# A change to a kernel

A Trainium2 kernel in raw Bass. Each change is traced through the code before it is run; then its result is given, and at the end why.

## The kernel

This version passes the check below. Parts that the changes do not touch are left out, as marked.

~~~python
from contextlib import ExitStack
import concourse.bass as bass
from concourse import mybir
F32 = mybir.dt.float32
F16 = mybir.dt.float16
I32 = mybir.dt.int32
U32 = mybir.dt.uint32
ALU = mybir.AluOpType
ACT = mybir.ActivationFunctionType
# ... lines 10 to 16 stand in the diff
GROUP = 4
class Lane:
    def __init__(self, sem):
        self.sem, self.value = sem, 0
    def add(self, by):
        self.value += by
        return (self, self.value)
class Queue:
    def __init__(self, lane):
        self.steps, self.lane, self.seen = [], lane, {}
    def put(self, issue, after=(), lane=None, by=1):
        waits = []
        for other, value in after:
            if self.seen.get(id(other), 0) < value:
                self.seen[id(other)] = value
                waits.append((other.sem, value))
        lane = lane or self.lane
        self.steps.append((waits, issue, lane.sem, by))
        return lane.add(by)
    def dma(self, lane, out, in_, after=()):
        return self.put(lambda e: e.dma_start(out, in_), after, lane, 16)
    def wait(self, event):
        self.steps.append(([(event[0].sem, event[1])], None, None, 0))
    def run(self, engine):
        for waits, issue, sem, by in self.steps:
            for other, value in waits:
                engine.wait_ge(other, value)
            if issue is not None:
                issue(engine).then_inc(sem, by)
def gnn_moe_kernel(nc, x, src, dst, w_root, w_neigh, b_gnn, rw1, rb1, rw2, rb2,
                   ew1, eb1, ew2, eb2, ew3, eb3, out):
    N, D = x.shape
    E = src.shape[0]
    NE, _, HID = ew1.shape
    RH = rw1.shape[1]
    KD = D // P
    KH = HID // P
    NB = -(-N // P)
    LAST = N - (NB - 1) * P
    FULL, TAIL = divmod(E, P)
    T = FULL + (TAIL > 0)
    NT = (E + NB * (P - 1)) // P
    TJ = -(-NT // P)
    W1 = D + 2
    W2 = 2 * D
    CODE = 256
    with ExitStack() as ctx:
        def sb(name, shape, dt=F32):
            return ctx.enter_context(nc.sbuf_tensor(name, shape, dt))
        def lane(name):
            return Lane(ctx.enter_context(nc.semaphore(name)))
        xn_table = nc.dram_tensor("xn_table", [NB * P, D], F32, kind="Internal").ap()
        h_table = nc.dram_tensor("h_table", [NB * P, D], F32, kind="Internal").ap()
        edge_list = nc.dram_tensor("edge_list", [P * NT, 1], F32, kind="Internal").ap()
        block_of = nc.dram_tensor("block_of", [1, P * TJ], I32, kind="Internal").ap()
        node = sb("node", [P, NB, D])
        big = sb("big", [P, NB * W2])
        rank = big[:, 0:NB * T // 2 + 1].bitcast(F16)[:, 0:NB * T].rearrange("p (b t) -> p b t", b=NB)
# ... lines 75 to 81 stand in the diff
        place = edges[:, 3 * T:4 * T]
        scratch = big[:, NB * T // 2 + 1:]
        bucket_i = scratch[:, 0:T].bitcast(I32)
# ... lines 85 to 93 stand in the diff
        ones = sb("ones", [P, P])
        idx = sb("idx", [P, NT], U32)
        local = sb("local", [P, NT])
        totals = sb("totals", [P, NB])
        base = sb("base", [P, NB])
        small = sb("small", [P, 8, NB])
        small_i = sb("small_i", [P, 2, NB], I32)
        seg = sb("seg", [P, TJ])
        seg_k = sb("seg_k", [P, TJ])
        seg_i = sb("seg_i", [P, TJ], I32)
        offs = sb("offs", [1, P * TJ], I32)
        stats = sb("stats", [P, NB, 6])
        mv = sb("mv", [P, NB, 2])
        rstd = sb("rstd", [P, NB])
        nsc = sb("nsc", [P, 3, NB])
        deg = sb("deg", [P, NB])
        rden = sb("rden", [P, NB])
        wg = sb("wg", [P, 2 * KD, D])
        bg = sb("bg", [1, D])
        tmp = sb("tmp", [P, 2, 2 * D])
        lhs = sb("lhs", [P, 2, 2 * KD * P])
        ps = [ctx.enter_context(nc.psum_tensor(f"ps{i}", [P, 512], F32)) for i in range(8)]
        pe, dve, act, pool, sp = (Queue(lane(f"s_{n}")) for n in ("pe", "dve", "act", "pool", "sp"))
        m_src = dve.put(lambda e: e.memset(src_i[:, FULL:T], NB * P))
        m_dst = dve.put(lambda e: e.memset(dst_i[:, FULL:T], 0))
        l_edges = lane("l_edges")
        for t, a in ((src_i, src), (dst_i, dst)):
            got_edges = sp.dma(l_edges, t[:, 0:FULL], a[0:P * FULL].rearrange("(p t) -> p t", p=P))
# ... lines 122 to 131 left out
        got_wg = sp.dma(l_w, bg[:, :], b_gnn.rearrange("(a n) -> a n", a=1))
        c_iota = pool.put(lambda e: e.iota(iota[:, :], [[1, P]], base=0, channel_multiplier=0,
# ... lines 134 to 139 left out
        c_id = pool.put(lambda e: e.affine_select(out=ident[:, :], in_=ident[:, :], compare_op=ALU.not_equal,
# ... lines 141 to 178 left out
        for b in range(NB):
            v_h = dve.put(lambda e, b=b: e.tensor_scalar(hot_h[b % 2], bucket_h, float(b), None, ALU.is_equal),
                          after=[v_scan[NB - 1]])
            if b == 0:
                v_place = dve.put(lambda e: e.scalar_tensor_tensor(place, rank[:, 0, :], base[:, 0:1], hot_h[0],
                                                                   ALU.add, ALU.mult), after=[v_h, v_base])
                continue
            v_t = dve.put(lambda e, b=b: e.scalar_tensor_tensor(term, rank[:, b, :], base[:, b:b + 1], hot_h[b % 2],
                                                                ALU.add, ALU.mult), after=[v_h, v_place])
            v_place = dve.put(lambda e: e.tensor_tensor(place, place, term, ALU.add), after=[v_t])
        place_i = bucket_i
        part_i = scratch[:, 2 * T:3 * T].bitcast(I32)
# ... lines 191 to 193 left out
        addr = edges[:, 0:T].bitcast(U32)
        v_addr = dve.put(lambda e: e.scalar_tensor_tensor(addr, part_i, float(NT), place_i, ALU.mult, ALU.add),
                         after=[v])
        assert TJ * NB <= 4 * D and 5 * T <= NB * (W2 - T // 2) - NB
        seen = tmp[:, :, :].rearrange("p a n -> p (a n)")[:, 0:TJ * NB].rearrange("p (j b) -> p j b", b=NB)
        v = dve.put(lambda e: e.tensor_tensor(seen, end_f.unsqueeze(1).to_broadcast([P, TJ, NB]),
                                              seg_k[:, :].unsqueeze(2).to_broadcast([P, TJ, NB]), ALU.is_le),
                    after=[v_end, c_segk])
        v = dve.put(lambda e: e.tensor_reduce(seg[:, :], seen, AX_X, ALU.add), after=[v])
        v = dve.put(lambda e: e.tensor_scalar(seg[:, :], seg[:, :], float(NB - 1), None, ALU.min), after=[v])
        v_seg = dve.put(lambda e: e.tensor_scalar(seg_i[:, :], seg[:, :], float(W2), None, ALU.mult), after=[v])
        l_seg = lane("l_seg")
        seg_out = sp.dma(l_seg, block_of.rearrange("a (p j) -> p (a j)", p=P), seg_i[:, :], after=[v_seg])
        got_offs = sp.dma(l_seg, offs[:, :], block_of, after=[seg_out])
        l_scatter = lane("l_scatter")
        for t in range(T):
            n = P if t < FULL else TAIL
# ... lines 211 to 237 stand in the diff
        ci = edges[:, NT:2 * NT].bitcast(I32)
        cl = edges[:, 2 * NT:3 * NT].bitcast(I32)
        v = dve.put(lambda e: e.tensor_copy(ci, coded), after=[listed, v_place])
# ... lines 241 to 249 stand in the diff
                    off = e.value_load(offs[0:1, k:k + 1], min_val=0, max_val=(NB - 1) * W2)
                    block = acc[:, bass.ds(off, width)]
                    return e.tensor_tensor(block, ps[k % BANKS][:, 0:width], block, ALU.add)
# ... lines 253 to 351 stand in the diff
        r1 = carve([KD, RH]).rearrange("p (k n) -> p k n", k=KD)
# ... lines 353 to 517 stand in the diff
        @block.sync
        def _(e):
            sp.run(e)
        @block.tensor
        def _(e):
            pe.run(e)
        @block.vector
        def _(e):
            dve.run(e)
        @block.scalar
        def _(e):
            act.run(e)
        @block.gpsimd
        def _(e):
# ... lines 532 to 535 left out
def kernel(**inputs):
# ... lines 537 to 541 left out
    for name in _INS:
        a = np.ascontiguousarray(inputs[name])
        arrays[f"in_{name}"] = a
        args.append(nc.dram_tensor(f"in_{name}", a.shape, mybir.dt.from_np(a.dtype), kind="ExternalInput").ap())
    args.append(nc.dram_tensor("result", arrays["in_x"].shape, F32, kind="ExternalOutput").ap())
    gnn_moe_kernel(nc, *args)
    done = run_bass_kernel_spmd(nc, [arrays], core_ids=[0])
    return done.results[0]["result"]
~~~

## The check

Each version is built for the chip and then run in the instruction-level simulator with its race detector on. The run must end, and the outputs must be finite and agree with the reference within bounds. A version can fail by a data race, a semaphore race, a deadlock, NaN or inf, wrong values, a read of memory that it has not written, or a refusal by the build. The simulator fills memory that was never written with NaN and refuses most reads of bytes that still belong to an earlier tile. The race detector takes semaphore waits and drains, with what follows from them, as order. Queue order serves between TensorE's matmuls and transposes, except in the row-tile case below; on another engine it does not order a compute instruction's write after an earlier compute instruction's read, whatever the distance. It also counts as data races, when nothing orders them, two engines on one PSUM bank and 32-partition quadrant, reads included; two matmuls from different row tiles of one tiling mode into one bank and quadrant; and two Pool instructions in which different Q7 cores both read or both write the same 16 partitions, the cores being counted from each operand's start partition. A wait on an engine's compute instruction covers its earlier compute instructions. Most reads of SBUF or PSUM bytes last written under another tensor's name are refused, padding included.

## Change 1, to the kernel above

~~~diff
--- before.py
+++ after.py
@@ -10,7 +10,8 @@
 AX_X = mybir.AxisListType.X
 P = 128
 EPS = 1e-5
-RING = 6
+SQUARES = 6
+HOTS = 6
 BANKS = 4
 LAG = 2
 TOP_PAD = 8
@@ -75,7 +76,9 @@
         acc = big[:, :]
         xnT = big[:, 0:NB * D].rearrange("p (b k m) -> p b k m", b=NB, k=KD)
         spare = big[:, NB * D:]
-        edges = sb("edges", [P, 4 * T])
+        SLOTS = 24
+        arena = sb("arena", [P, SLOTS * W1 + 2 * D])
+        edges = arena[:, 0:4 * T]
         src_i = edges[:, 0:T].bitcast(I32)
         dst_i = edges[:, T:2 * T].bitcast(I32)
         code = edges[:, 2 * T:3 * T]
@@ -85,9 +88,9 @@
         bucket_h = scratch[:, T:2 * T].bitcast(F16)[:, 0:T]
         hot_h = [scratch[:, (2 + i) * T:(3 + i) * T].bitcast(F16)[:, 0:T] for i in range(2)]
         term = scratch[:, 4 * T:5 * T]
-        work = sb("work", [P, RING * W2])
-        rows = work[:, :].rearrange("p (r w) -> p r w", r=RING)
-        hot = sb("hot", [P, RING, P])
+        rows1 = arena[:, 0:SLOTS * W1].rearrange("p (r w) -> p r w", w=W1)
+        rows2 = arena[:, 0:SLOTS * D].rearrange("p (r w) -> p r w", w=D)
+        hot = sb("hot", [P, HOTS, P])
         iota = sb("iota", [P, P])
         ident = sb("ident", [P, P])
         below = sb("below", [P, P])
@@ -211,27 +214,48 @@
             scattered = pool.put(lambda e, t=t, n=n: e.indirect_dma_start(
                 out=edge_list, out_offset=bass.IndirectOffsetOnAxis(ap=addr[0:n, t:t + 1], axis=0),
                 in_=code[0:n, t:t + 1], in_offset=None), after=[v_addr, list_zeroed], lane=l_scatter, by=16)
-        def layer_norm_scales(stat_events):
-            var, root, quot = nsc[:, 0, :], nsc[:, 1, :], nsc[:, 2, :]
-            v0 = dve.put(lambda e: e.tensor_scalar(var, mv[:, :, 1], EPS, None, ALU.add), after=stat_events)
+        def layer_norm_scales(stat_events, b0=0, n=NB):
+            var, root, quot = (nsc[:, i, b0:b0 + n] for i in range(3))
+            v0 = dve.put(lambda e: e.tensor_scalar(var, mv[:, b0:b0 + n, 1], EPS, None, ALU.add), after=stat_events)
             a0 = act.put(lambda e: e.activation(root, var, ACT.Sqrt), after=[v0])
             v1 = dve.put(lambda e: e.reciprocal(quot, root), after=[a0])
             v1 = dve.put(lambda e: e.tensor_tensor(quot, quot, var, ALU.mult), after=[v1])
             v1 = dve.put(lambda e: e.tensor_tensor(root, root, quot, ALU.add), after=[v1])
             v1 = dve.put(lambda e: e.tensor_scalar(root, root, 0.5, None, ALU.mult), after=[v1])
-            return dve.put(lambda e: e.reciprocal(rstd[:, :], root), after=[v1])
+            return dve.put(lambda e: e.reciprocal(rstd[:, b0:b0 + n], root), after=[v1])
         stat = [dve.put(lambda e, b=b: e.bn_stats(stats[:, b, :], node[:, b, :]), after=[got_x]) for b in range(NB)]
         v = [dve.put(lambda e, b=b: e.bn_aggr(mv[:, b, :], stats[:, b, :]), after=[stat[b]]) for b in range(NB)]
         v_rstd = layer_norm_scales(v)
         l_tab = lane("l_tab")
         CH = 7
+        xn_at = {}
+        def root_product(b):
+            for j in range(KD):
+                pe.put(lambda e, b=b, j=j: e.matmul(ps[6 + b % 2][:, 0:D], lhs[:, b % 2, j * P:(j + 1) * P],
+                                                    wg[:, j, :], start=(j == 0), stop=False),
+                       after=[moved[b], got_wg] + ([r_at[b - 2]] if b >= 2 else []))
+            prod[b] = pe.put(lambda e, b=b: e.matmul(ps[6 + b % 2][:, 0:D], ones[0:1, :], bg[:, :],
+                                                     start=False, stop=True))
+            r_at[b] = act.put(lambda e, b=b: e.activation(node[:, b, :], ps[6 + b % 2][:, 0:D], ACT.Copy),
+                              after=[prod[b], xn_written])
         for b in range(NB):
-            v_xn = dve.put(lambda e, b=b: e.tensor_scalar(node[:, b, :], node[:, b, :], mv[:, b, 0:1], rstd[:, b:b + 1],
+            xn_at[b] = v_xn = dve.put(lambda e, b=b: e.tensor_scalar(node[:, b, :], node[:, b, :], mv[:, b, 0:1], rstd[:, b:b + 1],
                                                           ALU.subtract, ALU.mult), after=[v_rstd])
             if b % CH == CH - 1 or b == NB - 1:
                 b0 = b - b % CH
                 xn_written = sp.dma(l_tab, xn_table[b0 * P:(b + 1) * P, :].rearrange("(b p) d -> p b d", p=P),
                                     node[:, b0:b + 1, :], after=[v_xn])
+        turned, moved, prod, r_at = {}, {}, {}, {}
+        for b in range(NB):
+            for j in range(KD):
+                turned[b] = pe.put(lambda e, b=b, j=j: e.transpose(ps[4 + b % 2][:, j * P:(j + 1) * P],
+                                                                   node[:, b, j * P:(j + 1) * P], ident[:, :]),
+                                   after=[xn_at[b], c_id] + ([moved[b - 2]] if b >= 2 else []))
+            moved[b] = act.put(lambda e, b=b: e.activation(lhs[:, b % 2, 0:D], ps[4 + b % 2][:, 0:D], ACT.Copy),
+                               after=[turned[b]] + ([prod[b - 2]] if b >= 2 else []))
+            if b:
+                root_product(b - 1)
+        root_product(NB - 1)
         l_list = lane("l_list")
         coded = edges[:, 0:NT]
         listed = sp.dma(l_list, coded, list_rows, after=[scattered])
@@ -241,9 +265,10 @@
         dve.put(lambda e: e.tensor_scalar(cl, ci, CODE - 1, None, ALU.bitwise_and), after=[v])
         v_idx = dve.put(lambda e: e.tensor_scalar(idx[:, :], ci.bitcast(U32), 8, None, ALU.logical_shift_right))
         v_local = dve.put(lambda e: e.tensor_scalar(local[:, :], cl, -1.0, None, ALU.add), after=[v_idx])
-        l_row = [lane(f"l_row{i}") for i in range(RING)]
+        l_row = [lane(f"l_row{i}") for i in range(SLOTS)]
         def edge_pass(table, table_written, width, first, square):
             ready = dve.put(lambda e: e.memset(acc, 0.0), after=first + [scattered])
+            ring = SLOTS - SQUARES if square else SLOTS
             hot_at, got, squared, summed, added = {}, {}, {}, {}, {}
             def add(k):
                 def issue(e):
@@ -253,99 +278,124 @@
                 added[k] = dve.put(issue, after=[summed[k], added.get(k - 1, ready), got_offs])
             for k in range(NT + LAG):
                 if k < NT:
-                    free = [summed[k - RING]] if k >= RING else list(first)
-                    got[k] = pool.put(lambda e, k=k: e.indirect_dma_start(
-                        out=rows[:, k % RING, 0:D], out_offset=None, in_=table,
+                    def free(depth):
+                        return [summed[k - depth]] if k >= depth else list(first)
+                    slot, sq = k % ring, ring + k % SQUARES
+                    row = rows2[:, slot, :] if square else rows1[:, slot, 0:D]
+                    got[k] = pool.put(lambda e, k=k, row=row: e.indirect_dma_start(
+                        out=row, out_offset=None, in_=table,
                         in_offset=bass.IndirectOffsetOnAxis(ap=idx[:, k:k + 1], axis=0)),
-                        after=[v_idx, table_written] + free, lane=l_row[k % RING], by=16)
+                        after=[v_idx, table_written] + free(ring), lane=l_row[slot], by=16)
                     hot_at[k] = dve.put(lambda e, k=k: e.tensor_scalar(
-                        hot[:, k % RING, :], iota[:, :], local[:, k:k + 1], None, ALU.is_equal),
-                        after=[v_local, c_iota] + free)
+                        hot[:, k % HOTS, :], iota[:, :], local[:, k:k + 1], None, ALU.is_equal),
+                        after=[v_local, c_iota] + free(HOTS))
                     need = [got[k], hot_at[k]]
+                    moving, total = rows1[:, slot, :], ps[k % BANKS][:, 0:width]
                     if square:
-                        squared[k] = act.put(lambda e, k=k: e.activation(
-                            rows[:, k % RING, D:W2], rows[:, k % RING, 0:D], ACT.Square),
-                            after=[got[k]] + free)
+                        squared[k] = act.put(lambda e, row=row, sq=sq: e.activation(rows2[:, sq, :], row, ACT.Square),
+                                             after=[got[k]] + free(SQUARES))
                         need.append(squared[k])
+                        moving = rows2[:, slot:sq + 1:sq - slot, :]
+                        total = total.rearrange("p (a w) -> p a w", a=2)
                     need += [added[k - BANKS]] if k >= BANKS else list(first)
-                    summed[k] = pe.put(lambda e, k=k: e.matmul(
-                        ps[k % BANKS][:, 0:width], hot[:, k % RING, :], rows[:, k % RING, 0:width],
-                        start=True, stop=True), after=need)
+                    summed[k] = pe.put(lambda e, k=k, moving=moving, total=total: e.matmul(
+                        total, hot[:, k % HOTS, :], moving, start=True, stop=True), after=need)
                 if k >= LAG:
                     add(k - LAG)
             return added[NT - 1]
-        v_one = dve.put(lambda e: e.memset(rows[:, :, D:W1], 1.0), after=[v_addr, v_local])
-        sums1 = edge_pass(xn_table, xn_written, W1, [v_one], False)
+        v_one = dve.put(lambda e: e.memset(rows1[:, :, D:W1], 1.0), after=[v_addr, v_local])
+        sums1 = edge_pass(xn_table, xn_written, W1, [v_one, r_at[NB - 1]], False)
         by_block = acc.rearrange("p (b w) -> p b w", w=W2)
         v_deg = dve.put(lambda e: e.tensor_copy(deg[:, :], by_block[:, :, D]), after=[sums1])
         v = dve.put(lambda e: e.tensor_scalar(rden[:, :], deg[:, :], 1.0, None, ALU.max), after=[v_deg])
         v_rden = dve.put(lambda e: e.reciprocal(rden[:, :], rden[:, :]), after=[v])
-        turned, moved, prod, h_at, h_written = {}, {}, {}, {}, None
-        for b in range(NB):
-            v_mean = dve.put(lambda e, b=b: e.tensor_scalar(tmp[:, b % 2, 0:D], by_block[:, b, 0:D], rden[:, b:b + 1],
-                                                            None, ALU.mult),
-                             after=[v_rden] + ([turned[b - 2]] if b >= 2 else []))
-            for j in range(2 * KD):
-                a = node[:, b, j * P:(j + 1) * P] if j < KD else tmp[:, b % 2, (j - KD) * P:(j - KD + 1) * P]
-                turned[b] = pe.put(lambda e, b=b, j=j, a=a: e.transpose(ps[4 + b % 2][:, j * P:(j + 1) * P], a,
-                                                                        ident[:, :]),
-                                   after=[v_mean, c_id] + ([moved[b - 2]] if b >= 2 else []))
-            moved[b] = act.put(lambda e, b=b: e.activation(lhs[:, b % 2, :], ps[4 + b % 2][:, :], ACT.Copy),
-                               after=[turned[b]] + ([prod[b - 2]] if b >= 2 else []))
-            for j in range(2 * KD):
-                pe.put(lambda e, b=b, j=j: e.matmul(ps[6 + b % 2][:, 0:D], lhs[:, b % 2, j * P:(j + 1) * P],
-                                                    wg[:, j, :], start=(j == 0), stop=False),
-                       after=[moved[b], got_wg] + ([h_at[b - 2]] if b >= 2 else []))
-            prod[b] = pe.put(lambda e, b=b: e.matmul(ps[6 + b % 2][:, 0:D], ones[0:1, :], bg[:, :],
-                                                     start=False, stop=True))
-            h_at[b] = dve.put(lambda e, b=b: e.tensor_scalar(node[:, b, :], ps[6 + b % 2][:, 0:D], 0.0, None, ALU.max),
-                              after=[prod[b]])
+        turned, moved, prod, h_at, v_mean, h_written = {}, {}, {}, {}, {}, None
+        HD = 3
+        mean = arena[:, 0:HD * D].rearrange("p (r d) -> p r d", d=D)
+        left = arena[:, HD * D:2 * HD * D].rearrange("p (r d) -> p r d", d=D)
+        pre = arena[:, 2 * HD * D:3 * HD * D].rearrange("p (r d) -> p r d", d=D)
+        def neighbour_product(b):
+            nonlocal h_written
+            for j in range(KD):
+                prod[b] = pe.put(lambda e, b=b, j=j: e.matmul(
+                    ps[HD + b % HD][:, 0:D], left[:, b % HD, j * P:(j + 1) * P], wg[:, KD + j, :],
+                    start=(j == 0), stop=(j == KD - 1)), after=[moved[b]] + ([h_at[b - HD]] if b >= HD else []))
+            v_pre = dve.put(lambda e, b=b: e.tensor_tensor(pre[:, b % HD, :], ps[HD + b % HD][:, 0:D],
+                                                           node[:, b, :], ALU.add),
+                            after=[prod[b], r_at[NB - 1]] + ([h_at[b - HD]] if b >= HD else []))
+            h_at[b] = act.put(lambda e, b=b: e.activation(node[:, b, :], pre[:, b % HD, :], ACT.Relu),
+                              after=[v_pre])
             if b % CH == CH - 1 or b == NB - 1:
                 b0 = b - b % CH
                 h_written = sp.dma(l_tab, h_table[b0 * P:(b + 1) * P, :].rearrange("(b p) d -> p b d", p=P),
                                    node[:, b0:b + 1, :], after=[h_at[b], xn_written])
-        sums2 = edge_pass(h_table, h_written, W2, [h_at[NB - 1], prod[NB - 1], turned[NB - 1]], True)
+        for b in range(NB + 1):
+            if b < NB:
+                v_mean[b] = dve.put(lambda e, b=b: e.tensor_scalar(
+                    mean[:, b % HD, :], by_block[:, b, 0:D], rden[:, b:b + 1], None, ALU.mult),
+                    after=[v_rden] + ([turned[b - HD]] if b >= HD else []))
+                for j in range(KD):
+                    turned[b] = pe.put(lambda e, b=b, j=j: e.transpose(
+                        ps[b % HD][:, j * P:(j + 1) * P], mean[:, b % HD, j * P:(j + 1) * P], ident[:, :]),
+                        after=[v_mean[b]] + ([moved[b - HD]] if b >= HD else [sums1]))
+                moved[b] = act.put(lambda e, b=b: e.activation(left[:, b % HD, :], ps[b % HD][:, 0:D], ACT.Copy),
+                                   after=[turned[b], sums1] + ([prod[b - HD]] if b >= HD else []))
+            if b:
+                neighbour_product(b - 1)
+        sums2 = edge_pass(h_table, h_written, W2, [h_at[NB - 1], prod[NB - 1]], True)
         sq = acc.rearrange("p (b w) -> p b w", w=W2)
+        XG = 7
         l_xr = [lane("l_xr0"), lane("l_xr1")]
-        XG = RING
-        xr = work[:, :].rearrange("p (h r d) -> p h r d", h=2, r=XG)
-        used = {}
-        x1_at, tanh_at = {}, {}
-        for b in range(NB):
-            g, r = divmod(b, XG)
-            if r == 0:
-                nb = min(XG, NB - b)
-                full = min(nb, NB - 1 - b)
-                wait_for = [sums2] + ([used[g - 2]] if g >= 2 else [])
+        xr = arena[:, 0:2 * XG * D].rearrange("p (h r d) -> p h r d", h=2, r=XG)
+        XD = 4
+        mid = arena[:, 2 * XG * D:2 * XG * D + 2 * XD * D].rearrange("p (r a d) -> p r a d", a=2, d=D)
+        used, x1_at, tanh_at, prod_at, got_xr, stat = {}, {}, {}, {}, {}, {}
+        def finish_x1(b):
+            g, i = divmod(b, XG)
+            hd, t1 = mid[:, b % XD, 0, :], mid[:, b % XD, 1, :]
+            v = dve.put(lambda e: e.tensor_tensor(t1, t1, sq[:, b, D:W2], ALU.add), after=[prod_at[b]])
+            tanh_at[b] = act.put(lambda e: e.activation(hd, t1, ACT.Tanh, scale=rden[:, b:b + 1]), after=[v])
+            if b:
+                add_x(b - 1)
+        def add_x(b):
+            g, i = divmod(b, XG)
+            used[g] = x1_at[b] = pool.put(lambda e: e.tensor_tensor(
+                node[:, b, :], mid[:, b % XD, 0, :], xr[:, g % 2, i, :], ALU.add),
+                after=[tanh_at[b], got_xr[g], prod_at[b]])
+            stat[b] = dve.put(lambda e: e.bn_stats(stats[:, b, :], node[:, b, :]), after=[x1_at[b]])
+        for g in range(-(-NB // XG)):
+            b, nb = g * XG, min(XG, NB - g * XG)
+            full = min(nb, NB - 1 - b)
+            def reload(g=g, b=b, nb=nb, full=full):
+                wait_for = [used[g - 2]] if g >= 2 else [sums2]
                 if full:
-                    got = sp.dma(l_xr[g % 2], xr[:, g % 2, 0:full, :],
-                                 x[b * P:(b + full) * P, :].rearrange("(b p) d -> p b d", p=P), after=wait_for)
+                    got_xr[g] = sp.dma(l_xr[g % 2], xr[:, g % 2, 0:full, :],
+                                       x[b * P:(b + full) * P, :].rearrange("(b p) d -> p b d", p=P), after=wait_for)
                 if full < nb:
-                    zr = dve.put(lambda e, g=g, full=full: e.memset(xr[:, g % 2, full, :], 0.0), after=wait_for)
-                    got = sp.dma(l_xr[g % 2], xr[0:LAST, g % 2, full, :], x[(NB - 1) * P:N, :], after=[zr])
-            hd, t1 = tmp[:, b % 2, 0:D], tmp[:, b % 2, D:2 * D]
-            a_hd = act.put(lambda e, b=b, hd=hd: e.activation(hd, node[:, b, :], ACT.Copy, scale=deg[:, b:b + 1]),
-                           after=[sums2, h_at[NB - 1]] + ([x1_at[b - 2]] if b >= 2 else []))
-            v = dve.put(lambda e, b=b, hd=hd, t1=t1: e.scalar_tensor_tensor(t1, sq[:, b, 0:D], -2.0, hd, ALU.mult, ALU.add),
-                        after=[a_hd])
-            v = dve.put(lambda e, b=b, t1=t1: e.tensor_tensor(t1, t1, node[:, b, :], ALU.mult), after=[v])
-            v = dve.put(lambda e, b=b, t1=t1: e.tensor_tensor(t1, t1, sq[:, b, D:W2], ALU.add), after=[v])
-            tanh_at[b] = act.put(lambda e, b=b, hd=hd, t1=t1: e.activation(hd, t1, ACT.Tanh, scale=rden[:, b:b + 1]),
-                                 after=[v])
-            x1_at[b] = dve.put(lambda e, b=b, g=g, r=r, hd=hd: e.tensor_tensor(node[:, b, :], hd, xr[:, g % 2, r, :],
-                                                                              ALU.add), after=[tanh_at[b], got])
-            used[g] = x1_at[b]
-            stat[b] = dve.put(lambda e, b=b: e.bn_stats(stats[:, b, :], node[:, b, :]), after=[x1_at[b]])
-        free = spare
+                    zr = pool.put(lambda e: e.memset(xr[:, g % 2, full, :], 0.0), after=wait_for)
+                    got_xr[g] = sp.dma(l_xr[g % 2], xr[0:LAST, g % 2, full, :], x[(NB - 1) * P:N, :], after=[zr])
+            reload()
+            for b in range(b, b + nb):
+                hd, t1 = mid[:, b % XD, 0, :], mid[:, b % XD, 1, :]
+                a_hd = act.put(lambda e, b=b, hd=hd: e.activation(hd, node[:, b, :], ACT.Copy, scale=deg[:, b:b + 1]),
+                               after=[sums2, h_at[NB - 1]] + ([x1_at[b - XD]] if b >= XD else []))
+                v = dve.put(lambda e, b=b, hd=hd, t1=t1: e.scalar_tensor_tensor(
+                    t1, sq[:, b, 0:D], -2.0, hd, ALU.mult, ALU.add),
+                    after=[a_hd] + ([tanh_at[b - XD]] if b >= XD else []))
+                p_ = pool.put(lambda e, b=b, t1=t1: e.tensor_tensor(t1, t1, node[:, b, :], ALU.mult), after=[v])
+                prod_at[b] = p_
+                if b >= 1:
+                    finish_x1(b - 1)
+        finish_x1(NB - 1)
+        add_x(NB - 1)
         at = 0
         def carve(shape):
             nonlocal at
             n = 1
-            for s in shape:
-                n *= s
-            got = free[:, at:at + n]
+            for d in shape:
+                n *= d
             at += n
-            return got
+            return big[:, at - n:at]
         e1 = carve([NE, KD, HID]).rearrange("p (e k n) -> p e k n", e=NE, k=KD)
         e2 = carve([NE, KH, HID]).rearrange("p (e k n) -> p e k n", e=NE, k=KH)
         e3 = carve([NE, KH, D]).rearrange("p (e k n) -> p e k n", e=NE, k=KH)
@@ -353,165 +403,201 @@
         r2 = carve([NE])
         NBR = 2 * NE * KH + 1
         bias_rows = carve([P])[0:NBR, :]
+        row_b2 = carve([NE])[0:1, :]
+        row_b3 = carve([D])[0:NE, :]
+        loaded = -(-at // W2)
         bias_cols = carve([NBR])
         b1 = bias_cols[:, 0:NE * KH].rearrange("p (e k) -> p e k", e=NE)
         b2 = bias_cols[:, NE * KH:2 * NE * KH].rearrange("p (e k) -> p e k", e=NE)
         br1 = bias_cols[:, 2 * NE * KH:NBR]
-        logits = carve([NB, TOP_PAD]).rearrange("p (b n) -> p b n", b=NB)
-        top = carve([NB, TOP_PAD]).rearrange("p (b n) -> p b n", b=NB)
-        top_i = carve([NB, TOP_PAD]).rearrange("p (b n) -> p b n", b=NB)
-        gate = carve([NB, TOP_PAD]).rearrange("p (b n) -> p b n", b=NB)
-        pick = carve([NB, TOP_PAD]).rearrange("p (b n) -> p b n", b=NB)
-        row_b2 = carve([NE])[0:1, :]
-        row_b3 = carve([D])[0:NE, :]
+        wide = [P, GROUP, TOP_PAD]
+        def carve_small():
+            return carve(wide[1:]).rearrange("p (b n) -> p b n", b=GROUP)
+        logits = carve_small()
+        top, top_i, pick = carve_small(), carve_small(), carve_small()
+        gates = [carve_small(), carve_small()]
+        scal = carve([8, GROUP]).rearrange("p (a b) -> p a b", a=8)
         gateT = carve([GROUP * P])
-        assert at <= NB * (W2 - D)
-        h1 = edges[:, 0:KH * GROUP * P].rearrange("p (k m) -> p k m", k=KH)
-        h2 = edges[:, KH * GROUP * P:2 * KH * GROUP * P].rearrange("p (k m) -> p k m", k=KH)
+        xnT = [carve([GROUP, KD, P]).rearrange("p (b k m) -> p b k m", b=GROUP, k=KD) for _ in range(2)]
+        rh = carve([GROUP * P])
+        h1 = carve([KH, GROUP * P]).rearrange("p (k m) -> p k m", k=KH)
+        h2 = carve([KH, GROUP * P]).rearrange("p (k m) -> p k m", k=KH)
+        xn = [carve([GROUP, D]).rearrange("p (b d) -> p b d", b=GROUP) for _ in range(2)]
+        assert at <= NB * W2
         done1 = x1_at[NB - 1]
         l_ew = lane("l_ew")
-        for k_out, a in ((e1, ew1), (e2, ew2), (e3, ew3)):
-            sp.dma(l_ew, k_out, a.rearrange("e (k p) n -> p e k n", p=P), after=[done1])
-        sp.dma(l_ew, r1, rw1.rearrange("(k p) n -> p k n", p=P))
+        clear = [x1_at[loaded]]
+        sp.dma(l_ew, r1, rw1.rearrange("(k p) n -> p k n", p=P), after=clear)
         sp.dma(l_ew, r2, rw2)
         sp.dma(l_ew, bias_rows[0:NE * KH, :], eb1.rearrange("e (k p) -> (e k) p", p=P))
         sp.dma(l_ew, bias_rows[NE * KH:2 * NE * KH, :], eb2.rearrange("e (k p) -> (e k) p", p=P))
         sp.dma(l_ew, bias_rows[2 * NE * KH:NBR, :], rb1.rearrange("(a n) -> a n", a=1))
         sp.dma(l_ew, row_b2, rb2.rearrange("(a n) -> a n", a=1))
-        got_ew = sp.dma(l_ew, row_b3, eb3)
+        sp.dma(l_ew, row_b3, eb3)
+        for k_out, a in ((e1, ew1), (e2, ew2), (e3, ew3)):
+            got_ew = sp.dma(l_ew, k_out, a.rearrange("e (k p) n -> p e k n", p=P))
         t_bias = pe.put(lambda e: e.transpose(ps[7][:, 0:NBR], bias_rows, ident[0:NBR, 0:NBR]),
-                        after=[got_ew, h_at[NB - 1]])
-        got_bias = act.put(lambda e: e.activation(bias_cols, ps[7][:, 0:NBR], ACT.Copy), after=[t_bias])
+                        after=[got_ew, sums2])
+        got_bias = act.put(lambda e: e.activation(bias_cols, ps[7][:, 0:NBR], ACT.Copy), after=[t_bias, done1])
         v_lpad = dve.put(lambda e: e.memset(logits, -1e30), after=[done1])
-        v = [dve.put(lambda e, b=b: e.bn_aggr(mv[:, b, :], stats[:, b, :]), after=[stat[b]]) for b in range(NB)]
-        v_rstd = layer_norm_scales(v)
-        turned2, moved2, rh_ps, rh_at, log_at, log_ps = {}, {}, {}, {}, {}, {}
         groups = [range(g, min(g + GROUP, NB)) for g in range(0, NB, GROUP)]
-        for g, blocks in enumerate(groups):
+        xn_at, turned, moved, rh_at, log_ps, gate_at, gate_read, pick_read, xnT_read, gts_read = ({} for _ in range(10))
+        def scales(g):
+            blocks = groups[g]
             b0, n = blocks[0], len(blocks)
             for b in blocks:
-                v_xn = dve.put(lambda e, b=b: e.tensor_scalar(tmp[:, b % 2, 0:D], node[:, b, :], mv[:, b, 0:1],
-                                                              rstd[:, b:b + 1], ALU.subtract, ALU.mult),
-                               after=[v_rstd, done1] + ([turned2[b - 2]] if b >= 2 else []))
+                v = dve.put(lambda e, b=b: e.bn_aggr(mv[:, b, :], stats[:, b, :]), after=[stat[b]])
+            v_rstd = layer_norm_scales([v], b0, n)
+            for i, b in enumerate(blocks):
+                xn_at[g] = dve.put(lambda e, i=i, b=b: e.tensor_scalar(
+                    xn[g % 2][:, i, :], node[:, b, :], mv[:, b, 0:1], rstd[:, b:b + 1], ALU.subtract, ALU.mult),
+                    after=[v_rstd, done1] + ([turned[g - 2]] if g >= 2 else []))
+        def turn(g):
+            for i in range(len(groups[g])):
+                half = ps[6][:, (i % 2) * D:(i % 2 + 1) * D]
                 for k in range(KD):
-                    turned2[b] = pe.put(lambda e, b=b, k=k: e.transpose(ps[b % 2][:, k * P:(k + 1) * P],
-                                                                       tmp[:, b % 2, k * P:(k + 1) * P], ident[:, :]),
-                                        after=[v_xn] + ([moved2[b - 2]] if b >= 2 else [sums2]))
-                moved2[b] = act.put(lambda e, b=b: e.activation(xnT[:, b, :, :].rearrange("p k m -> p (k m)"),
-                                                                ps[b % 2][:, 0:D], ACT.Copy),
-                                    after=[turned2[b], done1])
+                    turned[g] = pe.put(lambda e, i=i, k=k, half=half: e.transpose(
+                        half[:, k * P:(k + 1) * P], xn[g % 2][:, i, k * P:(k + 1) * P], ident[:, :]),
+                        after=[xn_at[g]] + ([moved[g, i - 2]] if i >= 2 else [gate_at[g - 1]] if g else [got_bias]))
+                moved[g, i] = act.put(lambda e, i=i, half=half: e.activation(
+                    xnT[g % 2][:, i, :, :].rearrange("p k m -> p (k m)"), half, ACT.Copy),
+                    after=[turned[g], done1] + ([xnT_read[g - 2]] if g >= 2 else []))
+        def route(g):
+            n = len(groups[g])
             for k in range(KD):
-                rh_ps[g] = pe.put(lambda e, k=k, b0=b0, n=n, g=g: e.matmul(
-                    ps[2 + g % 2][:, 0:n * P], r1[:, k, :], xnT[:, b0:b0 + n, k, :],
-                    start=(k == 0), stop=(k == KD - 1)),
-                    after=[moved2[blocks[-1]], got_ew] + ([rh_at[g - 2]] if g >= 2 else [sums2]))
-            rh_at[g] = act.put(lambda e, g=g, n=n: e.activation(lhs[:, g % 2, 0:n * P], ps[2 + g % 2][:, 0:n * P],
-                                                                ACT.Relu, bias=br1),
-                               after=[rh_ps[g], prod[NB - 1], got_bias] + ([log_ps[g - 2]] if g >= 2 else []))
+                t = pe.put(lambda e, k=k: e.matmul(ps[7][:, 0:n * P], r1[:, k, :], xnT[g % 2][:, 0:n, k, :],
+                                                   start=(k == 0), stop=(k == KD - 1)),
+                           after=[moved[g, n - 1], got_bias] + ([gts_read[g - 2]] if g >= 2 else []))
+            rh_at[g] = act.put(lambda e: e.activation(rh[:, 0:n * P], ps[7][:, 0:n * P], ACT.Relu, bias=br1),
+                               after=[t, done1, got_bias] + ([log_ps[g - 1]] if g else []))
+        def choose(g):
+            n = len(groups[g])
             for i in range(n):
-                pe.put(lambda e, g=g, i=i: e.matmul(ps[4 + g % 2][:, i * TOP_PAD:i * TOP_PAD + NE],
-                                                    lhs[:, g % 2, i * P:(i + 1) * P], r2, start=True, stop=False),
-                       after=[rh_at[g]] + ([log_at[g - 2]] if g >= 2 else [h_at[NB - 1], moved[NB - 1]]))
-                log_ps[g] = pe.put(lambda e, g=g, i=i: e.matmul(ps[4 + g % 2][:, i * TOP_PAD:i * TOP_PAD + NE],
-                                                                ones[0:1, :], row_b2, start=False, stop=True))
-            log_at[g] = dve.put(lambda e, g=g, b0=b0, n=n: e.tensor_copy(
-                logits[:, b0:b0 + n, 0:NE],
-                ps[4 + g % 2][:, 0:n * TOP_PAD].rearrange("p (i m) -> p i m", m=TOP_PAD)[:, :, 0:NE]),
+                pe.put(lambda e, i=i: e.matmul(ps[6][:, i * TOP_PAD:i * TOP_PAD + NE], rh[:, i * P:(i + 1) * P], r2,
+                                               start=True, stop=False), after=[rh_at[g], moved[g, n - 1]])
+                log_ps[g] = pe.put(lambda e, i=i: e.matmul(ps[6][:, i * TOP_PAD:i * TOP_PAD + NE], ones[0:1, :],
+                                                           row_b2, start=False, stop=True))
+            v = dve.put(lambda e: e.tensor_copy(
+                logits[:, 0:n, 0:NE],
+                ps[6][:, 0:n * TOP_PAD].rearrange("p (i m) -> p i m", m=TOP_PAD)[:, :, 0:NE]),
                 after=[log_ps[g], v_lpad])
-        top_iu = top_i.bitcast(U32)
-        v_top = {}
-        for b in range(NB):
-            v_top[b] = dve.put(lambda e, b=b: e.max(top[:, b, :], logits[:, b, :]), after=[log_at[len(groups) - 1]])
-        for b in range(NB):
-            v_ti = dve.put(lambda e, b=b: e.max_index(top_iu[:, b, :], top[:, b, :], logits[:, b, :]), after=[v_top[b]])
-        maxi = top[:, :, 0:1].to_broadcast([P, NB, TOP_PAD])
-        v = dve.put(lambda e: e.tensor_tensor(pick, logits, maxi, ALU.subtract), after=[v_ti])
-        a_e = act.put(lambda e: e.activation(pick, pick, ACT.Exp), after=[v])
-        s_sum, s_p1, s_p2, s_w1, s_w2, s_d, s_i1, s_i2 = (small[:, i, :] for i in range(8))
-        v = dve.put(lambda e: e.tensor_reduce(s_sum, pick[:, :, 0:NE], AX_X, ALU.add), after=[a_e])
-        v_p1 = dve.put(lambda e: e.reciprocal(s_p1, s_sum), after=[v])
-        v = dve.put(lambda e: e.tensor_tensor(s_d, top[:, :, 1], top[:, :, 0], ALU.subtract))
-        a_e = act.put(lambda e: e.activation(s_p2, s_d, ACT.Exp), after=[v])
-        v = dve.put(lambda e: e.tensor_tensor(s_p2, s_p2, s_p1, ALU.mult), after=[a_e, v_p1])
-        v = dve.put(lambda e: e.tensor_tensor(s_d, s_p2, s_p1, ALU.subtract), after=[v])
-        a_e = act.put(lambda e: e.activation(s_w2, s_d, ACT.Exp), after=[v])
-        v = dve.put(lambda e: e.tensor_scalar(s_w1, s_w2, 1.0, None, ALU.add), after=[a_e])
-        v = dve.put(lambda e: e.reciprocal(s_w1, s_w1), after=[v])
-        v = dve.put(lambda e: e.tensor_tensor(s_w2, s_w2, s_w1, ALU.mult), after=[v])
-        dve.put(lambda e: e.tensor_copy(s_i1, top_iu[:, :, 0]))
-        v = dve.put(lambda e: e.tensor_copy(s_i2, top_iu[:, :, 1]))
-        wide = [P, NB, TOP_PAD]
-        numbers = iota[:, 0:TOP_PAD].unsqueeze(1).to_broadcast(wide)
-        dve.put(lambda e: e.tensor_tensor(gate, numbers, s_i1.unsqueeze(2).to_broadcast(wide), ALU.is_equal), after=[v])
-        v = dve.put(lambda e: e.tensor_tensor(pick, numbers, s_i2.unsqueeze(2).to_broadcast(wide), ALU.is_equal))
-        dve.put(lambda e: e.tensor_tensor(gate, gate, s_w1.unsqueeze(2).to_broadcast(wide), ALU.mult), after=[v])
-        v = dve.put(lambda e: e.tensor_tensor(pick, pick, s_w2.unsqueeze(2).to_broadcast(wide), ALU.mult))
-        v_gate = dve.put(lambda e: e.tensor_tensor(gate, gate, pick, ALU.add), after=[v])
+            top_u = top_i.bitcast(U32)
+            for i in range(n):
+                v_t = dve.put(lambda e, i=i: e.max(top[:, i, :], logits[:, i, :]), after=[v])
+            for i in range(n):
+                v_t = dve.put(lambda e, i=i: e.max_index(top_u[:, i, :], top[:, i, :], logits[:, i, :]), after=[v_t])
+            shape = [P, n, TOP_PAD]
+            pk, gt = pick[:, 0:n, :], gates[g % 2][:, 0:n, :]
+            s_sum, s_p1, s_p2, s_w1, s_w2, s_d, s_i1, s_i2 = (scal[:, i, 0:n] for i in range(8))
+            v = dve.put(lambda e: e.tensor_tensor(pk, logits[:, 0:n, :], top[:, 0:n, 0:1].to_broadcast(shape),
+                                                  ALU.subtract), after=[v_t])
+            a = act.put(lambda e: e.activation(pk, pk, ACT.Exp), after=[v])
+            v = dve.put(lambda e: e.tensor_tensor(s_d, top[:, 0:n, 1], top[:, 0:n, 0], ALU.subtract))
+            a2 = act.put(lambda e: e.activation(s_p2, s_d, ACT.Exp), after=[v])
+            v = dve.put(lambda e: e.tensor_reduce(s_sum, pk[:, :, 0:NE], AX_X, ALU.add), after=[a])
+            v = dve.put(lambda e: e.reciprocal(s_p1, s_sum), after=[v])
+            v = dve.put(lambda e: e.tensor_tensor(s_p2, s_p2, s_p1, ALU.mult), after=[a2, v])
+            v = dve.put(lambda e: e.tensor_tensor(s_d, s_p2, s_p1, ALU.subtract), after=[v])
+            a = act.put(lambda e: e.activation(s_w2, s_d, ACT.Exp), after=[v])
+            dve.put(lambda e: e.tensor_copy(s_i1, top_u[:, 0:n, 0]))
+            v = dve.put(lambda e: e.tensor_copy(s_i2, top_u[:, 0:n, 1]))
+            numbers = iota[:, 0:TOP_PAD].unsqueeze(1).to_broadcast(shape)
+            dve.put(lambda e: e.tensor_tensor(gt, numbers, s_i1.unsqueeze(2).to_broadcast(shape), ALU.is_equal),
+                    after=[v] + ([gate_read[g - 2]] if g >= 2 else []))
+            v = dve.put(lambda e: e.tensor_tensor(pk, numbers, s_i2.unsqueeze(2).to_broadcast(shape), ALU.is_equal))
+            v1 = dve.put(lambda e: e.tensor_scalar(s_w1, s_w2, 1.0, None, ALU.add), after=[a])
+            v1 = dve.put(lambda e: e.reciprocal(s_w1, s_w1), after=[v1])
+            v1 = dve.put(lambda e: e.tensor_tensor(s_w2, s_w2, s_w1, ALU.mult), after=[v1])
+            dve.put(lambda e: e.tensor_tensor(gt, gt, s_w1.unsqueeze(2).to_broadcast(shape), ALU.mult))
+            v = dve.put(lambda e: e.tensor_tensor(pk, pk, s_w2.unsqueeze(2).to_broadcast(shape), ALU.mult), after=[v1])
+            gate_at[g] = dve.put(lambda e: e.tensor_tensor(gt, gt, pk, ALU.add), after=[v])
         l_out = lane("l_out")
-        h1_ps, h1_at, h2_ps, h2_at, y_ps, y_at = {}, {}, {}, {}, {}, {}
-        gt_at = {}
-        bias_read = None
-        router_read = [log_at[len(groups) - 1], rh_at[len(groups) - 1], moved2[NB - 1]]
+        h1_at, h2_at, h1_read, y_at = {}, {}, {}, {}
+        YS = 4
         n_y = 0
-        y_last = {}
-        for g, blocks in enumerate(groups):
+        y_read = {}
+        def y_place(i):
+            return ps[4 + i % YS // 2][:, (i % 2) * D:(i % 2 + 1) * D]
+        def layer1(g, ex):
+            n = len(groups[g])
+            for m in range(KH):
+                for k in range(KD):
+                    t = pe.put(lambda e, m=m, k=k: e.matmul(
+                        ps[m][:, 0:n * P], e1[:, ex, k, m * P:(m + 1) * P], xnT[g % 2][:, 0:n, k, :],
+                        start=(k == 0), stop=(k == KD - 1)),
+                        after=[moved[g, n - 1], got_bias] + ([h1_at[m]] if m in h1_at else []))
+                h1_at[m] = act.put(lambda e, m=m: e.activation(
+                    h1[:, m, 0:n * P], ps[m][:, 0:n * P], ACT.Relu, bias=b1[:, ex, m:m + 1]),
+                    after=[t, done1] + h1_read.get("all", []))
+            xnT_read[g] = t
+        def layer2(g, ex):
+            n = len(groups[g])
+            for m in range(KH):
+                for k in range(KH):
+                    t = pe.put(lambda e, m=m, k=k: e.matmul(
+                        ps[2 + m][:, 0:n * P], e2[:, ex, k, m * P:(m + 1) * P], h1[:, k, 0:n * P],
+                        start=(k == 0), stop=(k == KH - 1)),
+                        after=[h1_at[k]] + ([h2_at[m]] if m in h2_at else []))
+                h2_at[m] = act.put(lambda e, m=m: e.activation(
+                    h2[:, m, 0:n * P], ps[2 + m][:, 0:n * P], ACT.Relu, bias=b2[:, ex, m:m + 1]),
+                    after=[t, done1] + y_read.get("all", []))
+            h1_read["all"] = [t]
+        def layer3(g, ex):
+            nonlocal n_y
+            n = len(groups[g])
+            for i, b in enumerate(groups[g]):
+                for k in range(KH):
+                    t = pe.put(lambda e, i=i, k=k, at=y_place(n_y): e.matmul(
+                        at, h2[:, k, i * P:(i + 1) * P], e3[:, ex, k, :], start=(k == 0), stop=(k == KH - 1)),
+                        after=[h2_at[k]] + ([y_at[n_y - YS]] if n_y >= YS else []))
+                y_at[n_y] = dve.put(lambda e, i=i, b=b, at=y_place(n_y): e.scalar_tensor_tensor(
+                    node[:, b, :], at, gates[g % 2][:, i, ex:ex + 1], node[:, b, :], ALU.mult, ALU.add),
+                    after=[t, gate_at[g]] + ([y_at[n_y - n]] if n_y >= n else []))
+                n_y += 1
+            y_read["all"] = [t]
+        def last_bias(g):
+            nonlocal n_y
+            n = len(groups[g])
+            for i in range(n):
+                t = pe.put(lambda e, i=i: e.transpose(ps[7][0:NE, i * P:(i + 1) * P], gates[g % 2][:, i, 0:NE],
+                                                      ident[:, :]),
+                           after=[gate_at[g], rh_at[min(g + 1, len(groups) - 1)]])
+            gts_read[g] = act.put(lambda e: e.activation(gateT[0:NE, 0:n * P], ps[7][0:NE, 0:n * P], ACT.Copy),
+                                  after=[t, done1] + y_read.get("bias", []))
+            gate_read[g] = t
+            for i, b in enumerate(groups[g]):
+                t = pe.put(lambda e, i=i, at=y_place(n_y): e.matmul(at, gateT[0:NE, i * P:(i + 1) * P], row_b3,
+                                                                    start=True, stop=True),
+                           after=[gts_read[g], y_at[n_y - YS]])
+                y_at[n_y] = dve.put(lambda e, b=b, at=y_place(n_y): e.tensor_tensor(
+                    node[:, b, :], at, node[:, b, :], ALU.add), after=[t, y_at[n_y - n]])
+                n_y += 1
+            y_read["bias"] = [t]
+        def store(g):
+            blocks = groups[g]
             b0, n = blocks[0], len(blocks)
-            for ex in range(NE):
-                s = (g, ex)
-                prev = (g, ex - 1) if ex else (g - 1, NE - 1)
-                for m in range(KH):
-                    for k in range(KD):
-                        h1_ps[s, m] = pe.put(lambda e, m=m, k=k, ex=ex, b0=b0, n=n: e.matmul(
-                            ps[m][:, 0:n * P], e1[:, ex, k, m * P:(m + 1) * P], xnT[:, b0:b0 + n, k, :],
-                            start=(k == 0), stop=(k == KD - 1)),
-                            after=[h1_at[prev, m]] if (prev, m) in h1_at else router_read)
-                    fr = [h2_ps[prev, KH - 1]] if (prev, KH - 1) in h2_ps else [v_local, scattered]
-                    h1_at[s, m] = act.put(lambda e, m=m, ex=ex, n=n: e.activation(
-                        h1[:, m, 0:n * P], ps[m][:, 0:n * P], ACT.Relu, bias=b1[:, ex, m:m + 1]),
-                        after=[h1_ps[s, m]] + fr)
-                for m in range(KH):
-                    for k in range(KH):
-                        h2_ps[s, m] = pe.put(lambda e, m=m, k=k, ex=ex, n=n: e.matmul(
-                            ps[2 + m][:, 0:n * P], e2[:, ex, k, m * P:(m + 1) * P], h1[:, k, 0:n * P],
-                            start=(k == 0), stop=(k == KH - 1)),
-                            after=[h1_at[s, k]] + ([h2_at[prev, m]] if (prev, m) in h2_at else router_read))
-                    fr = [y_last[prev]] if prev in y_last else [v_local, scattered]
-                    h2_at[s, m] = act.put(lambda e, m=m, ex=ex, n=n: e.activation(
-                        h2[:, m, 0:n * P], ps[2 + m][:, 0:n * P], ACT.Relu, bias=b2[:, ex, m:m + 1]),
-                        after=[h2_ps[s, m]] + fr)
-                for i, b in enumerate(blocks):
-                    bank = 4 + n_y % 3
-                    for k in range(KH):
-                        y = pe.put(lambda e, i=i, k=k, ex=ex, bank=bank: e.matmul(
-                            ps[bank][:, 0:D], h2[:, k, i * P:(i + 1) * P], e3[:, ex, k, :],
-                            start=(k == 0), stop=(k == KH - 1)),
-                            after=[h2_at[s, k]] + ([y_at[n_y - 3]] if n_y >= 3 else router_read))
-                    y_last[s] = y
-                    y_at[n_y] = dve.put(lambda e, b=b, ex=ex, bank=bank: e.scalar_tensor_tensor(
-                        node[:, b, :], ps[bank][:, 0:D], gate[:, b, ex:ex + 1], node[:, b, :], ALU.mult, ALU.add),
-                        after=[y, v_gate] + ([y_at[n_y - n]] if n_y >= n else []))
-                    n_y += 1
-            for i, b in enumerate(blocks):
-                t = pe.put(lambda e, i=i, b=b: e.transpose(ps[7][0:NE, i * P:(i + 1) * P], gate[:, b, 0:NE],
-                                                           ident[:, :]),
-                           after=[v_gate] + ([bias_read] if bias_read else []))
-            gt_at[g] = act.put(lambda e, n=n: e.activation(gateT[0:NE, 0:n * P], ps[7][0:NE, 0:n * P], ACT.Copy),
-                               after=[t])
-            for i, b in enumerate(blocks):
-                bank = 4 + n_y % 3
-                y = pe.put(lambda e, i=i, bank=bank: e.matmul(ps[bank][:, 0:D], gateT[0:NE, i * P:(i + 1) * P],
-                                                              row_b3, start=True, stop=True),
-                           after=[gt_at[g], y_at[n_y - 3]])
-                bias_read = y
-                y_at[n_y] = dve.put(lambda e, b=b, bank=bank: e.tensor_tensor(
-                    node[:, b, :], ps[bank][:, 0:D], node[:, b, :], ALU.add), after=[y, y_at[n_y - n]])
-                n_y += 1
             full = n if blocks[-1] < NB - 1 else n - 1
             if full:
-                stored = sp.dma(l_out, out[b0 * P:(b0 + full) * P, :].rearrange("(b p) d -> p b d", p=P),
-                                node[:, b0:b0 + full, :], after=[y_at[n_y - 1]])
+                done = sp.dma(l_out, out[b0 * P:(b0 + full) * P, :].rearrange("(b p) d -> p b d", p=P),
+                              node[:, b0:b0 + full, :], after=[y_at[n_y - 1]])
             if full < n:
-                stored = sp.dma(l_out, out[(NB - 1) * P:N, :], node[0:LAST, NB - 1, :], after=[y_at[n_y - 1]])
+                done = sp.dma(l_out, out[(NB - 1) * P:N, :], node[0:LAST, NB - 1, :], after=[y_at[n_y - 1]])
+            return done
+        for step in (scales, turn, route, choose):
+            step(0)
+        layer1(0, 0)
+        for g in range(len(groups)):
+            for ex in range(NE):
+                layer2(g, ex)
+                if ex + 1 < NE:
+                    layer1(g, ex + 1)
+                elif g + 1 < len(groups):
+                    layer1(g + 1, 0)
+                layer3(g, ex)
+                if g + 1 < len(groups) and ex < 4:
+                    (scales, turn, route, choose)[ex](g + 1)
+            last_bias(g)
+            stored = store(g)
         for done in (stored, h_written, seg_out, list_zeroed, scattered):
             sp.wait(done)
         block = ctx.enter_context(nc.Block())
~~~

### Trace

1. The diff, in order.
   - `RING` splits into `SQUARES = 6` and `HOTS = 6`.
   - `edges` and `work` merge into `arena`, viewed as `rows1`, `rows2` and `edges`.
   - `layer_norm_scales` takes a block range.
   - The root product `root_product` moves before pass 1 (banks 4 to 7, `lhs`, `node`).
   - `edge_pass` gets 24 or 18 gather slots, with separate square slots.
   - The neighbour product uses `mean`, `left`, `pre` and banks 0 to 5.
   - The x1 stage shares work with Pool through `mid` and `xr`.
   - The router goes group by group through banks 6 and 7. `carve` now takes all of `big`.
   - The expert layers use banks 0 to 3 for h1/h2 and `y_place` halves of banks 4 and 5 for y.

2. Arena handover from `edges` to `rows1`. Can `v_one` overwrite code or addresses that are still being read? It waits `v_addr, v_local`. `v_local` follows `v` on DVE, which waits `listed`, and `listed` waits `scattered`, the last value on `l_scatter`. The scatter reads have therefore ended. Gathers of pass 1 wait `first`, which holds `v_one` and `r_at[NB - 1]`. Closed.

3. Root product. PE order is T0, T1, R0, T2, R1. T2 waits `moved[0]`, R2 waits `r_at[0]`, and `moved[2]` waits `prod[0]`, all issued earlier. `r_at[b]` overwrites `node` after `xn_written`, the total on `l_tab`, and after `prod[b]`, which follows the transpose of `node`. Transposes use banks 4 and 5 and products 6 and 7, one whole bank per parity. The reuse waits cover whole banks. Closed.

4. Pass 2 slots. With `ring = 18`, k=0 gives slot 0, sq 18, slice `0:19:18`, so slots 0 and 18. k=17 gives slot 17, sq 23, slice `17:24:6`, so 17 and 23. k=18 gives slot 0, sq 18 again. The slice always names two rows, and `total` is [128, 2, 256] for D=256. k=18 waits `summed[0]` for the gather and `summed[12]` for the square and the hot tile. The lanes `l_row` change mapping between passes, but pass 2 gathers wait `prod[NB - 1]`, and PE had waited for every pass 1 gather. Inside pass 2 PE waits `squared[k]`, so the ACT wait on a lane is past before that lane is incremented again. Closed by `after=[got[k]] + free(SQUARES)` and `need.append(squared[k])`.

5. Neighbour product. Banks are b%3 for the transpose and 3+b%3 for the product. b=0 uses 0 and 3, b=1 uses 1 and 4, b=3 uses 0 and 3 again after `moved[0]` and `h_at[0]`. Bank 3 was read by pass 1 adds; `moved[b]` waits `sums1`. `mean` waits `turned[b-3]`, `left` waits `prod[b-3]`, `pre` waits `h_at[b-3]`. Each bank holds one block at a time. Closed.

6. x1 stage. `xr` takes arena columns 0 to 14D and `mid` 14D to 22D. The arena has 24·258+512 = 6704 columns, over 26D at D=256. In iteration b the latest finished call is `add_x(b-3)`, made in iteration b-1, so `x1_at[b - 4]` and `tanh_at[b - 4]` exist. For g=2, b=14, `used[0]` was last set by `add_x(6)`, already issued. Pool operands `mid`, `xr` and `node` are all SBUF, which GpSimd may touch. Closed.

7. Overwriting `big` early. `clear = [x1_at[loaded]]` with `loaded` rounded up covers every block below the weight area, since `x1_at[b]` follows the tanh that follows the `sq` read. Views above that area wait `done1`. Closed.

8. Router transposes, `turn(g)`. The lines are `half = ps[6][:, (i % 2) * D:(i % 2 + 1) * D]` and `after=[xn_at[g]] + ([moved[g, i - 2]] if i >= 2 else [gate_at[g - 1]] if g else [got_bias])`. `ps[6]` is [P, 512] fp32, 2 KiB per partition, one bank. By hand for g=0:
   - i=0: PE writes columns 0..255 of bank 6 after `got_bias`.
   - ACT `moved[0, 0]` waits `turned[0]` and `done1`, then reads columns 0..255.
   - i=1: PE writes columns 256..511 of the same bank. Its waits are `xn_at[0]` and `got_bias`, both already seen, so no new wait is issued.
   
   Does anything order the i=1 transposes with the ACT read for i=0? `moved[0, 0]` is not among their waits, and that ACT read waits only for the i=0 transposes. The sets of columns differ, but bank and partitions 0..127 are equal. At i=2 PE waits `moved[0, 0]` and writes half 0 while `moved[0, 1]` may be reading half 1. The Trainium skill's PSUM page says a TensorE write and a ScalarE read in one bank and quadrant collide even at disjoint columns. The check counts this as a data race. The suspicion stands.

9. Expert output, `layer3`. `y_place(i)` gives `ps[4 + i % YS // 2]` with half i%2. n_y=0 is bank 4, columns 0..255; n_y=1 is bank 4, columns 256..511; n_y=2 and 3 are bank 5. The PE wait is `[y_at[n_y - YS]] if n_y >= YS`. For n_y=1 it has only `h2_at[k]`, while DVE reads bank 4 half 0 for `y_at[0]`. At n_y=4, PE waits `y_at[0]` only and writes bank 4 half 0, while DVE may be reading half 1 for `y_at[1]`. It is the same fault, between TensorE and VectorE. The replaced code gave each block its own bank with `bank = 4 + n_y % 3`. `last_bias` repeats the pattern.

10. Remaining places. `choose` writes logits to bank 6 after `moved[g, n - 1]`, the last ACT read, and the next `turn` waits `gate_at[g - 1]`, so that use of the bank is ordered. In `last_bias` the bank 7 transposes wait `rh_at` of the next group, and `route` waits `gts_read[g - 2]`; for group g+1 that is `gts_read[g - 1]`, issued. The first `layer1(g + 1, 0)` comes after `turn(g + 1)`. No wait names an event that comes later on its own chain, so no cycle is seen.

11. Build side. `at` is bounded by its assert; `NB` and `NE` are not printed, so the sum cannot be formed. A `nonlocal h_written` binding exists before the nested function. Lambdas that run late use parameters or defaults, and `xnT` is rebound only to the list they want. Nothing printed points to a refusal.

12. Weighing. Slots, lanes and reuse waits hold in the arena stages. The half-bank sharing in `turn` comes first and leaves a PE write unordered with an ACT read of bank 6; `layer3` does the same with DVE in banks 4 and 5. The missing order follows from the wait lists, not from timing. The forecast is a report of a PSUM bank race, in bank 6 first by program order.

Verdict before the run: it fails with a data race (chance of passing: 5 in 100).

### Result

The version failed with a data race.

~~~text
PsumBankConflict: PSUM bank conflict (core 0): Activation READ(ps6) and the earlier PE WRITE(ps6) both use PSUM bank 6, partitions 0-31, and nothing orders them: the earlier instruction is PE instruction #2204 and engine Activation is only synchronized with PE instructions through #2202.
Prior Instruction I-6957 :  PE Matmult out=[dt.float32@ps6_set+384:[[512, 128], [1, 128]]] in=[dt.float32@ident_set:[[128, 128], [1, 128]], dt.float32@big_set+15621:[[25088, 128], [1, 128]]] start_tensor_calc=True stop_tensor_calc=True is_transpose=True tile_size=(128, 128) tile_position=(0, 0)  update:S[s_pe]++1
Current Instruction I-45133 : ACT Activation wait:S[s_pe]>=2202 out=[dt.float32@big_set+10629:[[25088, 128], [1, 256]]] in=[dt.float32@ps6_set:[[512, 128], [1, 256]], 0, 1, 0] func=ActivationFunctionType.Copy  update:S[s_act]++1
~~~

## Trying a fix

Step 8 found this. PE #2204 writes bank 6 at column 384 (`i = 1`), while Activation's `moved[0, 0]` reads columns 0 to 255, synchronized only through #2202. Step 9's bank 4 and 5 halves share the slip. Each bank needs its last reader finished before refilling.

~~~diff
--- before.py
+++ after.py
@@ -459,5 +459,5 @@
                     turned[g] = pe.put(lambda e, i=i, k=k, half=half: e.transpose(
                         half[:, k * P:(k + 1) * P], xn[g % 2][:, i, k * P:(k + 1) * P], ident[:, :]),
-                        after=[xn_at[g]] + ([moved[g, i - 2]] if i >= 2 else [gate_at[g - 1]] if g else [got_bias]))
+                        after=[xn_at[g]] + ([moved[g, i - 1]] if i >= 1 else [gate_at[g - 1]] if g else [got_bias]))
                 moved[g, i] = act.put(lambda e, i=i, half=half: e.activation(
                     xnT[g % 2][:, i, :, :].rearrange("p k m -> p (k m)"), half, ACT.Copy),
@@ -514,9 +514,9 @@
         l_out = lane("l_out")
         h1_at, h2_at, h1_read, y_at = {}, {}, {}, {}
-        YS = 4
+        YS = 2
         n_y = 0
         y_read = {}
         def y_place(i):
-            return ps[4 + i % YS // 2][:, (i % 2) * D:(i % 2 + 1) * D]
+            return ps[4 + i % YS][:, 0:D]
         def layer1(g, ex):
             n = len(groups[g])
~~~

Every refill of bank 6 in `turn` now waits for the preceding ACT copy. Expert outputs alternate between whole banks 4 and 5, and PE waits for `y_at[n_y - 2]`, their last DVE reader. These waits name events issued earlier, so no cycle appears, and no space is added. The remaining risk is a later race or wrong value that the early stop hid; bank 7, the gates and the `h1` and `h2` reuse look ordered. Chance of passing: 84 in 100.

The patched version passed the check.

The pass confirms that the patched version has no reported race, deadlock or wrong value; it was not run on a chip. The patch cures the fault. It gives up overlap: in `turn` a block's transposes no longer run beside the previous block's copy, and two expert outputs instead of four can be in flight. The `YS` and `y_place` edits also mend `last_bias`. No run tested them alone, so their need rests on the wait lists.

## Why change 1 failed

The deciding rule, in the message and in the Trainium skill's PSUM page, counts bank and 32-partition quadrant, not columns. Before the change, the router's transposes gave each block its own bank by `ps[b % 2]`, so waiting for `moved2[b - 2]` covered the whole bank. With two blocks in one bank, the same distance of two protects only a half.

A chip would be harmed if the accesses overlap in time: the PSUM page measured error 1004 and wrong read data for such pairs, disjoint columns included.

The trace in hindsight. The forecast made before the run was right, and step 8 decided it. One detail is false: step 9 says that at n_y=4 PE may write bank 4 while DVE reads it for `y_at[1]`. `scales(1)` is issued between `layer3(0, 0)` and `layer2(0, 1)`. Its ACT square root waits for a DVE instruction that follows `y_at[0]` to `y_at[3]`, and PE then waits for the later `h2_at[k]`, so that pair is ordered. The n_y=1 case of step 9 stands. The second fault, PE against DVE in banks 4 and 5, was not reported by any run; its wait lists show it, and the patched version does not have it. Step 11's open doubt about a build refusal is settled, since the program was built and reached the checker. Step 11 left the `big` sum open because `NB` and `NE` were not printed; the row length 25088 with `W2` = 512 now gives `NB` = 49.

To carry over. When a change packs two blocks into halves of one PSUM bank, check that, in every 32-partition quadrant that both touch, each PE write is ordered with every access of another engine to that whole bank, not just with those of its own half. The order may come from a direct wait or follow from other waits, as in the n_y=4 case.
